# A change to a kernel

A Trainium2 kernel in raw Bass. Each change is traced through the code before it is run; then its result is given, and at the end why.

## The inputs

The reference program's inputs, by name, type and shape:

~~~text
x: float32 [4, 256, 256]
ctx_1024: float32 [4, 256, 128]
fside_BxSx2_0: float32 [4, 256, 2]
g_xattn: float32 [1]
g_ffn: float32 [1]
L0_xattn_Wq: float32 [256, 256]
L0_xattn_Wkv: float32 [128, 512]
L0_xattn_Wout: float32 [256, 256]
L0_xattn_bout: float32 [256]
L0_ffn_router_weight: float32 [64, 256]
L0_ffn_gate_up_proj: float32 [64, 256, 192]
L0_ffn_down_proj: float32 [64, 96, 256]
~~~

## The kernel

This version passes the check below. Parts that the changes do not touch are left out, as marked.

~~~python
from contextlib import ExitStack
import concourse.bass as bass
from concourse import mybir
P = 128
F32 = mybir.dt.float32
BF16 = mybir.dt.bfloat16
U32 = mybir.dt.uint32
I32 = mybir.dt.int32
ALU = mybir.AluOpType
ACT = mybir.ActivationFunctionType
AX = mybir.AxisListType
PARTS = 64
# ... lines 13 to 18 stand in the diff
TOPK = 8
TWO_PI = 6.283185307179586
PI_F = 3.1415925
MAGIC = 12582912.0
def need(eng, sem, value):
    if isinstance(value, int) and value <= 0:
        return
    eng.wait_ge(sem, value)
def hold(eng, sem, value):
    eng.wait_ge(sem, value)
    eng.nop(nofuse=True)
class Links:
    def __init__(self, eng, sem, base):
        self.eng, self.sem, self.base, self.n = eng, sem, base, 0
    def link(self, ins):
        self.n += 1
        ins.then_inc(self.sem, 1)
        hold(self.eng, self.sem, self.base + self.n)
# ... lines 37 to 39 left out
def flamingo(nc, x, ctx_1024, fside_BxSx2_0, g_xattn, g_ffn, L0_xattn_Wq, L0_xattn_Wkv, L0_xattn_Wout,
             L0_xattn_bout, L0_ffn_router_weight, L0_ffn_gate_up_proj, L0_ffn_down_proj, out):
    B, N, D = x.shape
    CD = ctx_1024.shape[2]
    HD = 8
    H = D // HD
    T = B * N
    NT = T // P
    TB = N // P
    G = H // 4
    E, _, I2 = L0_ffn_gate_up_proj.shape
    I = I2 // 2
    C = P
    DC = D // P
    ROW = D + E + 4
    ID = D + E
    ITEMS = B * G
    SCALE = float(HD) ** -0.5
    NSC = TB * TOPK
# ... lines 59 to 69 left out
    with ExitStack() as ctx:
        arena = (nc.sbuf_base + 63) // 64 * 64
        top = [arena]
        def at(name, shape, dt, offset):
            return nc.alloc_sbuf_tensor_at(name, shape, dt, offset=offset)
        def sb(name, shape, dt):
            n = 4 if dt != BF16 else 2
            for s in shape[1:]:
                n *= s
            here = top[0]
            top[0] = (here + n + 31) // 32 * 32
            return at(name, shape, dt, here)
        def sem(name):
            return ctx.enter_context(nc.semaphore(name))
# ... lines 84 to 86 left out
        gu_base = top[0]
        wgu = sb("wgu", [P, E, DC * I2], F32)
        late = gu_base + LATE * DC * I2 * 4
        end_of_weights = top[0]
        top[0] = late
        qsp = sb("qsp", [P, 2 * TB * H * PARTS], BF16)
# ... lines 93 to 106 stand in the diff
        identb = sb("identb", [P, P], BF16)
        before = sb("before", [P, P], BF16)
        onesb = sb("onesb", [P, P], BF16)
        onesr = sb("onesr", [1, P], F32)
        slot0 = sb("slot0", [P, TB * E], F32)
        slot_i = sb("slot_i", [P, TB * E], I32)
        ids = sb("ids", [P, NT], I32)
        half_neg = sb("half_neg", [P, NT], F32)
        gates = sb("gates", [P, 4], F32)
        wrT = sb("wrT", [P, DC, E], F32)
# ... lines 117 to 123 stand in the diff
        logit = sb("logit", [P, TB, E], F32)
        best = sb("best", [P, TB, 8], F32)
# ... lines 126 to 132 left out
        wrec = sb("wrec", [P, TB], F32)
        place = sb("place", [P, TB, E], F32)
# ... lines 135 to 140 stand in the diff
        ctxT = sb("ctxT", [P, N], F32)
        wq = sb("wq", [P, DC * D], F32)
        wkv = sb("wkv", [P, 2 * D], F32)
        otsb = sb("otsb", [P, 2, N], F32)
        attn = sb("attn", [P, TB, D], F32)
        attnT = sb("attnT", [P, DC, N], F32)
        xT = sb("xT", [P, DC, N], F32)
        wout = sb("wout", [P, DC * D], F32)
# ... lines 149 to 153 left out
        rden = sb("rden", [P, TB, 4], F32)
        stat1 = sb("stat1", [P, NT, 6], F32)
# ... lines 156 to 161 stand in the diff
        ye = sb("ye", [P, RING, D], F32)
        xeT = sb("xeT", [P, 2, DC * C], F32)
        hsb = sb("hsb", [P, 2, I], F32)
# ... lines 165 to 170 stand in the diff
        ang_at = late - 4 * NT * CD - 4 * D - 6 * NT * 4 * 4
        ang, turns, red, cosr, over = (at(f"angle{i}", [P, NT, 4], F32, ang_at + i * NT * 4 * 4) for i in range(5))
        zrow = at("zrow", [P, ROW], F32, (ang_at - 4 * ROW) // 32 * 32)
        early = LATE - 8
        psT1 = psum("psT1", [P, 4 * N], BF16)
        psT2 = psum("psT2", [P, 4 * N], BF16)
        psS = [psum(f"psS{i}", [P, 2 * N], F32) for i in range(2)]
        psST = [psum(f"psST{i}", [P, 2 * N], F32) for i in range(2)]
        psO = psum("psO", [P, 2 * N], F32)
        psX = psum("psX", [P, 2 * N], F32)
# ... lines 181 to 187 left out
        acc_done = [sem(f"acc_done{a}") for a in range(ACCS)]
        slots_filled, acc_filled = sem("slots_filled"), sem("acc_filled")
# ... lines 190 to 201 left out
        s_full, max_done, mhi_done, m_ready = sem("s_full"), sem("max_done"), sem("mhi_done"), sem("m_ready")
        t2_full, qm_ready = sem("t2_full"), sem("qm_ready")
        st_full, exp_done, pv_done = sem("st_full"), sem("exp_done"), sem("pv_done")
# ... lines 205 to 212 stand in the diff
        xeT_full, xeT_ready, gu_full, sg_ready, h_ready = (
            sem("xeT_full"), sem("xeT_ready"), sem("gu_full"), sem("sg_ready"), sem("h_ready"))
        hT_full, hT_ready, y_full, ye_ready = sem("hT_full"), sem("hT_ready"), sem("y_full"), sem("ye_ready")
        fin_in = [sem(f"fin_in{a}") for a in range(ACCS)]
# ... lines 217 to 236 stand in the diff
        def use(region, b, name):
            if region == "pro":
                return prep.index(name)
            if region == "first":
                return len(prep) + FIRST.index(name)
            if region == "middle":
# ... lines 243 to 249 left out
        def item(region, b, g, back):
            if region == "tail" and g >= back:
                return None
            if g >= back:
                return b, g - back
            return None if region == "first" else (b - 1, g - back + G)
# ... lines 256 to 262 left out
        def _(sp):
            sp.dma_start(xall[:], xf).then_inc(x_in, 16)
            sp.dma_start(pos[:], posf).then_inc(small_in, 16)
            sp.dma_start(wq[:], L0_xattn_Wq.rearrange("(p c) n -> p (c n)", c=DC)).then_inc(wproj_in, 16)
# ... lines 267 to 269 left out
            sp.dma_start(gates[:, 0:1], g_xattn.partition_broadcast(P)).then_inc(small_in, 16)
            sp.dma_start(gates[:, 1:2], g_ffn.partition_broadcast(P)).then_inc(small_in, 16)
            sp.dma_start(wout[:], L0_xattn_Wout.rearrange("(p c) n -> p (c n)", c=DC)).then_inc(wproj_in, 16)
            sp.dma_start(bout[:], L0_xattn_bout.rearrange("(a n) -> a n", a=1)).then_inc(wproj_in, 16)
            sp.wait_ge(zrow_ready, 1)
            sp.dma_start(slots.rearrange("(e c) r -> c e r", c=C),
                         zrow[:].unsqueeze(1).to_broadcast([P, E, ROW])).then_inc(slots_filled, 16)
# ... lines 277 to 279 left out
            for a in range(ACCS):
                sp.dma_start(acc[a].rearrange("(t p) d -> p t d", p=P),
                             zrow[:, 0:D].unsqueeze(1).to_broadcast([P, NT + 1, D])).then_inc(acc_filled, 16)
# ... lines 283 to 289 left out
            sp.wait_ge(slots_filled, 16)
            sp.wait_ge(acc_filled, 16 * ACCS)
            load_gu(early // 8)
            sp.wait_ge(pv_done, ITEMS)
            sp.wait_ge(qm_ready, ITEMS)
            for i in range(early // 8 + 1, E // 8):
                load_gu(i)
            sp.wait_ge(scattered, 16 * NSC * B)
            def load_slots(e, r):
                sp.dma_start(xe[:, r, :], slots[bass.ds(e * C, C), :]).then_inc(xe_in[r], 16)
            for r in range(RING):
                load_slots(r, r)
            with sp.Fori(1, E // RING) as it:
                for r in range(RING):
                    sp.wait_ge(acc_done[r % ACCS], 16 * (2 * it + r // ACCS - 1))
                    load_slots(it * RING + r, r)
            for a in range(ACCS):
                sp.wait_ge(acc_done[a], 16 * (E // ACCS))
# ... lines 308 to 310 left out
            for h in range(2):
                sp.wait_ge(out_ready, h + 1)
                sp.dma_start(of[:, h * 4:h * 4 + 4, :], xall[:, h * 4:h * 4 + 4, :]).then_inc(out_done, 16)
            sp.wait_ge(out_done, 32)
        @block.tensor
        def _(pe):
# ... lines 317 to 323 left out
            def do(region, b, name):
# ... lines 325 to 342 left out
                elif name == "attnT":
                    for t in range(TB):
                        for c in range(DC):
                            last = pe.transpose(psX[:, (c * TB + t) * P:(c * TB + t + 1) * P], attn[:, t, c::DC], identf[:])
                elif name == "wout":
                    for t in range(TB):
                        pe.matmul(psX[:, t * D:(t + 1) * D], onesr[:], bout[:], start=True, stop=False)
                        for c in range(DC):
                            last = pe.matmul(psX[:, t * D:(t + 1) * D], attnT[:, c, t * P:(t + 1) * P],
                                             wout[:, c * D:(c + 1) * D], start=False, stop=(c == DC - 1))
                elif name == "ynT":
# ... lines 354 to 360 stand in the diff
                            last = pe.matmul(psX[:, t * E:(t + 1) * E], xT[:, c, t * P:(t + 1) * P], wrT[:, c, :],
                                             start=(c == 0), stop=(c == DC - 1))
                elif name == "rank":
                    pe.wait_ge(chosen_ready, b)
                    pe.matmul(psX[:, 0:E], before[:], chosenb[:, 0, :], start=True, stop=False)
                    pe.matmul(psX[:, 0:E], onesb[:], seen[:], start=False, stop=True)
                    pe.matmul(psX[:, E:2 * E], before[:], chosenb[:, 1, :], start=True, stop=False)
# ... lines 368 to 370 left out
            def t1(b, g, par):
                if g == 0:
                    pe.wait_ge(split_done, 2 * (b + 1))
                need(pe, qk_ready, b * G + g)
                for src, o in ((qsp, 0), (ksp, 2 * N)):
                    for ct in range(2):
                        for t in range(TB):
                            col = par * (TB * H * PARTS) + t * H * PARTS + (4 * g + 2 * ct) * PARTS
# ... lines 379 to 392 stand in the diff
                    for t in range(TB):
                        col = par * (TB * H * PARTS) + t * H * PARTS + (4 * g + 2 * ct) * PARTS
# ... lines 395 to 410 stand in the diff
                if g == 0:
                    pe.wait_ge(v_ready, b + 1)
                for kc in range(TB):
                    for j in range(4):
                        last = pe.matmul(psO[32 * j:32 * j + 32, 0:N],
                                         vaug[:, kc, (4 * g + j) * VCOLS:(4 * g + j + 1) * VCOLS],
                                         probs[:, g % 2, (2 * j + kc) * N:(2 * j + kc + 1) * N],
                                         start=(kc == 0), stop=(kc == TB - 1))
                last.then_inc(pv_done, 1)
            def ot(region, b, g, bi, gi):
                bank_x(region, b, f"ot{g}")
                pe.wait_ge(ot_ready, bi * G + gi + 1)
                for t in range(TB):
# ... lines 424 to 461 stand in the diff
                do("pro", -1, name)
            pe.wait_ge(pads, 3)
            t1(0, 0, 0)
            def batch(region, b):
# ... lines 466 to 472 stand in the diff
            pe.wait_ge(psx_free, BASE_TAIL + len(TAIL))
            for s in (*wd_in, *wgu_in):
                pe.wait_ge(s, 16)
            def to_cols(e, par, r, rounds):
                pe.wait_ge(xe_in[r], 16 * rounds)
                need(pe, xeT_ready, e - 1)
                for c in range(DC):
# ... lines 480 to 488 left out
            def turn_h(e, par):
                pe.wait_ge(h_ready, e + 1)
                need(pe, hT_ready, e - 1)
                pe.transpose(bank_hT[par][0:I, 0:C], hsb[:, par, :], identf[:]).then_inc(hT_full, 1)
# ... lines 493 to 496 left out
            def estep(s, k, it=0):
                first, final = isinstance(s, int) and s < 1, isinstance(s, int) and s > E - 3
# ... lines 499 to 516 left out
        def _(act):
# ... lines 518 to 525 left out
            act.activation(gates[:, 2:4], gates[:, 0:2], ACT.Tanh).then_inc(gates_ready, 1)
            def take_ctx(b):
                act.copy(ctxc[:], ctxall[:, bass.ds(b * TB, TB), :]).then_inc(ctxc_ready, 1)
            def do(region, b, name):
                if name in ("wout", "logit", "rank"):
                    return
                act.wait_ge(psx_full, use(region, b, name) + 1)
                if name in ("xnT", "ynT"):
                    act.copy(xT[:].rearrange("p c n -> p (c n)"), psX[:]).then_inc(psx_free, 1)
                elif name == "ctxT":
                    act.copy(ctxT[:], psX[:, 0:N]).then_inc(psx_free, 1)
                elif name == "q":
                    need(act, q_rot, b + 1)
# ... lines 539 to 544 stand in the diff
                elif name == "attnT":
                    act.copy(attnT[:].rearrange("p c n -> p (c n)"), psX[:]).then_inc(psx_free, 1)
            def evac_qk(n, slot):
                act.wait_ge(t1_full, n + 1)
                act.copy(qk[:, slot, :], psT1[:]).then_inc(qk_ready, 1)
            def expo(b, g, j):
                act.wait_ge(st_full, b * H + 4 * g + j + 1)
                if j == 0:
                    need(act, pv_done, b * G + g - 1)
                act.activation(probs[:, g % 2, j * 2 * N:(j + 1) * 2 * N], psST[j % 2][:], ACT.Exp,
                               scale=SCALE).then_inc(exp_done, 1)
            def evac_ot(b, g):
                act.wait_ge(pv_done, b * G + g + 1)
                act.copy(otsb[:, g % 2, :], psO[:, 0:N]).then_inc(ot_ready, 1)
            def copy_v(b):
                act.wait_ge(v_staged, TB * (b + 1))
                act.copy(vaug[:].rearrange("p t (h c) -> p (t h) c", c=VCOLS)[:, :, 0:HD],
                         vstage[:].rearrange("p t (h d) -> p (t h) d", d=HD)).then_inc(v_ready, 1)
            def weights_of(b):
                act.wait_ge(nbest_ready, b)
                for t in range(TB):
# ... lines 566 to 595 stand in the diff
            for name in prep:
                do("pro", -1, name)
            evac_qk(0, 0)
            def batch(region, b):
# ... lines 600 to 606 stand in the diff
            weights_of(B)
            def silu(e, par):
                act.wait_ge(gu_full, e + 1)
                need(act, h_ready, e - 1)
                act.activation(sg[:, par, :], bank_gu[par][:, 0:I], ACT.Silu).then_inc(sg_ready, 1)
            def weigh(e, r, rounds):
                act.wait_ge(y_full, e + 1)
                need(act, acc_done[r % ACCS], 16 * (2 * rounds + r // ACCS - 1))
                act.activation(ye[:, r, :], bank_y[r % 2][:, 0:D], ACT.Copy,
                               scale=xe[:, r, bass.ds(D + e, 1)]).then_inc(ye_ready, 1)
# ... lines 617 to 631 left out
        def _(dve):
# ... lines 633 to 650 left out
            dve.tensor_copy(wrT[:].rearrange("p c e -> p (c e)"), psO[:, 0:DC * E]).then_inc(wrT_ready, 1)
            dve.wait_ge(x_in, 16)
            with dve.Fori(0, NT) as t:
                dve.bn_stats(stat1[:, bass.ds(t, 1), :].rearrange("p a s -> p (a s)"),
                             xall[:, bass.ds(t, 1), :].rearrange("p a d -> p (a d)")).then_inc(stat_links, 1)
# ... lines 656 to 666 left out
            def split(b, what, part, links):
                src, dst = (qsb, qsp) if what == "q" else (ksb, ksp)
                size = TB * H * PARTS
                to = dst[:, bass.ds((b % 2) * size, size)].rearrange("p (n r d) -> p n r d", r=PARTS // HD, d=HD)
                v = src[:].rearrange("p (n d) -> p n d", d=HD)
                r = rest[:].rearrange("p (n d) -> p n d", d=HD)
                n = TB * H
                def spread(ap, k):
                    return ap.unsqueeze(2).to_broadcast([P, n, k, HD])
                if part == 0:
                    dve.wait_ge(q_rot if what == "q" else k_rot, b + 1)
                    if what == "q":
                        links.link(dve.tensor_copy(to[:, :, 0:3, :], spread(v, 3)))
                    else:
                        dve.tensor_copy(to[:, :, 4:6, :], spread(v, 2))
                        links.link(dve.tensor_copy(to[:, :, 0, :], v))
                elif part == 1:
                    links.link(dve.tensor_tensor(r, v, to[:, :, 0, :], ALU.subtract))
                elif part == 2:
                    links.link(dve.tensor_copy(to[:, :, 3:5, :] if what == "q" else to[:, :, 1:4:2, :], spread(r, 2)))
                else:
                    dve.tensor_tensor(to[:, :, 5 if what == "q" else 2, :], r, to[:, :, 3, :],
                                      ALU.subtract).then_inc(split_done, 1)
            SPLIT_LINKS = 6
            SPLIT = {4: [("q", 0), ("q", 1)], 5: [("q", 2), ("q", 3)], 6: [("k", 0), ("k", 1)], 7: [("k", 2), ("k", 3)]}
            def row_max(b, g, j):
                dve.wait_ge(s_full, b * H + 4 * g + j + 1)
                if j == 0:
                    need(dve, m_ready, b * G + g - 1)
                dve.tensor_reduce(nmax[:, g % 2, :, j], psS[j % 2][:].rearrange("p (t k) -> p t k", t=TB), AX.X, ALU.max,
                                  negate=True).then_inc(max_done, 1)
            def store_max(b, g):
                size = TB * H * PARTS
                to = qsp[:, bass.ds((b % 2) * size, size)].rearrange("p (t h r) -> p t h r", t=TB, r=PARTS)
                to = to[:, :, 4 * g:4 * g + 4, :]
                dve.wait_ge(max_done, b * H + 4 * g + 4)
                dve.tensor_copy(to[:, :, :, PROD], nmax[:, g % 2]).then_inc(mhi_done, 1)
                dve.wait_ge(mhi_done, b * G + g + 1)
# ... lines 705 to 711 stand in the diff
                o = psX[:, 0:2 * P].rearrange("p (t j c) -> p t j c", t=TB, j=4)
                dve.reciprocal(rden[:], o[:, :, :, DEN]).then_inc(rden_done, 1)
                dve.wait_ge(rden_done, bi * G + gi + 1)
                dve.tensor_tensor(attn[:, :, gi * 32:(gi + 1) * 32].rearrange("p t (j d) -> p t j d", d=HD),
                                  o[:, :, :, 0:HD], rden[:].unsqueeze(3).to_broadcast([P, TB, 4, HD]),
                                  ALU.mult).then_inc(psx_free, 1)
            LN_LINKS, ROUTE_LINKS = 2, 11
            def residual(region, b):
                n = use(region, b, "wout")
                mine = xall[:, bass.ds((b - 1) * TB, TB), :]
                dve.wait_ge(psx_full, n + 1)
                dve.scalar_tensor_tensor(mine, psX[:].rearrange("p (t d) -> p t d", t=TB), gates[:, 2:3], mine,
                                         ALU.mult, ALU.add).then_inc(psx_free, 1)
                hold(dve, psx_free, n + 1)
                L = Links(dve, ln_links, (b - 1) * LN_LINKS)
                for t in range(TB):
                    last = dve.bn_stats(stat2[:, t, :], xall[:, bass.ds((b - 1) * TB + t, 1), :].rearrange("p a d -> p (a d)"))
                L.link(last)
                for t in range(TB):
                    last = dve.bn_aggr(mv2[:, t, :], stat2[:, t, :])
                L.link(last)
# ... lines 733 to 741 stand in the diff
                n = use(region, b, "logit")
                dve.wait_ge(psx_full, n + 1)
                dve.tensor_copy(logit[:].rearrange("p t e -> p (t e)"), psX[:, 0:TB * E]).then_inc(psx_free, 1)
                hold(dve, psx_free, n + 1)
                for t in range(TB):
                    last = dve.max(best[:, t, :], logit[:, t, :])
                L.link(last)
                dve.tensor_scalar(nbest[:], best[:, :, 0], -1.0, None, ALU.mult).then_inc(nbest_ready, 1)
                for t in range(TB):
                    last = dve.match_replace(cut[:, t, :], best[:, t, :], logit[:, t, :], -3.0e38)
                L.link(last)
                L.link(dve.tensor_tensor(chosen[:], cut[:], logit[:], ALU.not_equal))
                dve.tensor_copy(chosenb[:], chosen[:]).then_inc(chosen_ready, 1)
            def assign(region, b, L):
                dve.wait_ge(expl_ready, b)
# ... lines 757 to 764 stand in the diff
                dve.tensor_scalar(drop[:], rank, float(C), 2.0 * E * C, ALU.is_ge, ALU.mult)
                L.link(dve.tensor_tensor(place[:], rank, slot0[:].rearrange("p (t e) -> p t e", t=TB), ALU.add))
                dve.tensor_tensor(place[:], place[:], drop[:], ALU.max).then_inc(psx_free, 1)
                dve.wait_ge(psx_free, n + 1)
                L.link(dve.scalar_tensor_tensor(place[:], place[:], 1.0, chosen[:], ALU.add, ALU.mult))
# ... lines 770 to 813 stand in the diff
            links = Links(dve, split_links, 0)
            for what in ("q", "k"):
                for part in range(4):
                    split(0, what, part, links)
            assert links.n == SPLIT_LINKS, links.n
            def batch(region, b):
                links = Links(dve, split_links, (b + 1) * SPLIT_LINKS)
                route = Links(dve, route_links, (b - 1) * ROUTE_LINKS)
# ... lines 822 to 828 stand in the diff
            second_norm(B)
            choose("tail", B, route)
            assign("tail", B, route)
            def evac_xT(e, par):
                dve.wait_ge(xeT_full, e + 1)
                need(dve, gu_full, e - 1)
                dve.tensor_copy(xeT[:, par, :], bank_xT[par][:, 0:DC * C]).then_inc(xeT_ready, 1)
            def times_up(e, par):
                dve.wait_ge(sg_ready, e + 1)
                need(dve, hT_full, e - 1)
                dve.tensor_tensor(hsb[:, par, :], bank_gu[par][:, I:I2], sg[:, par, :], ALU.mult).then_inc(h_ready, 1)
# ... lines 840 to 854 left out
            with dve.Fori(0, LOOPS) as it:
                for k in range(3, RING + 3):
# ... lines 857 to 872 stand in the diff
            pool.wait_ge(pool_links, 1)
            pool.iota(zrow[:, ID:ID + 1].bitcast(I32), [[0, 1]], base=T, channel_multiplier=1).then_inc(zrow_ready, 1)
            pool.memset(identf[:], 0.0).then_inc(pool_links, 1)
            pool.memset(before[:], 0.0).then_inc(pool_links, 1)
            pool.wait_ge(pool_links, 3)
            pool.affine_select(out=identf[:], in_=identf[:], compare_op=ALU.not_equal, fill=1.0, base=0,
# ... lines 879 to 886 left out
            pool.tensor_copy(identb[:], identf[:]).then_inc(consts, 1)
            q16 = qsp[:].rearrange("p (n r) -> p n r", r=PARTS)
            k16 = ksp[:].rearrange("p (n r) -> p n r", r=PARTS)
            pool.memset(q16[:, :, PROD:PARTS].bitcast(F32), 0.0).then_inc(pads, 1)
            pool.memset(k16[:, :, MAXROWS:PARTS].bitcast(F32), 0.0)
            pool.memset(k16[:, :, PROD:MAXROWS], 1.0).then_inc(pads, 1)
# ... lines 893 to 899 left out
            pool.memset(rows[:, :, ID:ROW], 0.0).then_inc(rows_ready, 1)
            pool.wait_ge(stats1, 1)
            pool.tensor_scalar(rstd1[:], mv1[:, :, 1], 1e-5, None, ALU.add).then_inc(pool_links, 1)
# ... lines 903 to 905 left out
            def rotate(region, b, what):
# ... lines 907 to 914 left out
                L = Links(pool, rope_links, (b + 1) * 2 + (0 if what == "q" else 1))
# ... lines 916 to 922 left out
                for o in range(2):
                    s = sinT[:, bass.ds((b + 1) * TB, TB), o::2].unsqueeze(2).to_broadcast([P, TB, H, HD // 2])
                    vo = buf[:].rearrange("p (t h f a) -> p t h f a", t=TB, h=H, a=2)[:, :, :, :, 1 - o]
                    ro = rt2[:].rearrange("p (t h f a) -> p t h f a", t=TB, h=H, a=2)[:, :, :, :, o]
                    last = pool.tensor_tensor(ro, vo, s, ALU.mult)
                L.link(last)
                pool.tensor_tensor(buf[:], rt[:], rt2[:], ALU.add).then_inc(done, 1)
            def root(b):
                pool.wait_ge(stats2, b)
# ... lines 932 to 949 stand in the diff
                if region != "last":
                    rotate(region, b, "q")
                    rotate(region, b, "k")
# ... lines 953 to 958 stand in the diff
            def add_rows(e, r, rounds):
                pool.wait_ge(ye_ready, e + 1)
                hold(pool, acc_done[r % ACCS], 16 * (2 * rounds + r // ACCS))
                pool.indirect_dma_start(out=acc[r % ACCS],
# ... lines 963 to 968 stand in the diff
_INS = ["x", "ctx_1024", "fside_BxSx2_0", "g_xattn", "g_ffn", "L0_xattn_Wq", "L0_xattn_Wkv", "L0_xattn_Wout",
        "L0_xattn_bout", "L0_ffn_router_weight", "L0_ffn_gate_up_proj", "L0_ffn_down_proj"]
def kernel(**inputs):
# ... lines 972 to 977 left out
    for name in _INS:
        a = _np.ascontiguousarray(inputs[name])
        arrays[f"in_{name}"] = a
        args.append(nc.dram_tensor(f"in_{name}", a.shape, _mybir.dt.from_np(a.dtype), kind="ExternalInput").ap())
# ... lines 982 to 986 left out
~~~

## The check

Each version is built for the chip and then run in the instruction-level simulator with its race detector on. The run must end, and the outputs must be finite and agree with the reference within bounds. A version can fail by a data race, a semaphore race, a deadlock, NaN or inf, wrong values, a read of memory that it has not written, or a refusal by the build. The simulator fills memory that was never written with NaN and refuses most reads of bytes that still belong to an earlier tile.

## Change 1, to the kernel above

~~~diff
--- before.py
+++ after.py
@@ -13,6 +13,7 @@
 PROD = 48
 MAXROWS = 50
 VCOLS = 32
+LAG = 4
 DEN = 8
 ACCS = 4
 RING = 8
@@ -93,14 +94,11 @@
         ksp = sb("ksp", [P, 2 * TB * H * PARTS], BF16)
         probs = sb("probs", [P, 2, 4 * 2 * N], F32)
         vaug = sb("vaug", [P, TB, H * VCOLS], F32)
-        qk = sb("qk", [P, 2, 4 * N], BF16)
-        qm = sb("qm", [P, 2 * N], BF16)
-        vstage = sb("vstage", [P, TB, D], F32)
+        qk = sb("qk", [P, 4, 4 * N], BF16)
+        qm = sb("qm", [P, 2, 2 * N], BF16)
         qsb = sb("qsb", [P, TB * D], F32)
         ksb = sb("ksb", [P, TB * D], F32)
-        rt = sb("rt", [P, TB * D], F32)
-        rt2 = sb("rt2", [P, TB * D], F32)
-        assert top[0] <= end_of_weights
+        assert top[0] <= end_of_weights, (top[0], end_of_weights)
         top[0] = end_of_weights
         xall = sb("xall", [P, NT, D], F32)
         identf = sb("identf", [P, P], F32)
@@ -117,7 +115,6 @@
         stat2 = sb("stat2", [P, TB, 6], F32)
         mv2 = sb("mv2", [P, TB, 2], F32)
         rstd2 = sb("rstd2", [P, TB], F32)
-        ybuf = sb("ybuf", [P, TB, D], F32)
         wbuf = sb("wbuf", [P, TB, E], F32)
         rows = sb("rows", [P, TB, ROW], F32)
         idx = sb("idx", [P, TB, TOPK], U32)
@@ -135,6 +132,9 @@
         drop = sb("drop", [P, TB, E], F32)
         best8 = sb("best8", [P, TB, TOPK], F32)
         shared = top[0]
+        rt = sb("rt", [P, TB * D], F32)
+        vstage = sb("vstage", [P, TB, D], F32)
+        rt2 = sb("rt2", [P, TB * D], F32)
         rest = sb("rest", [P, TB * D], F32)
         xn = sb("xn", [P, TB, D], F32)
         ctxc = sb("ctxc", [P, TB, CD], F32)
@@ -156,6 +156,7 @@
         mv1 = sb("mv1", [P, NT, 2], F32)
         rstd1 = sb("rstd1", [P, NT], F32)
         end_attn = top[0]
+        print('ATT',end_attn, nc.sbuf_usable_end, shared)
         assert end_attn <= nc.sbuf_usable_end, (end_attn, nc.sbuf_usable_end)
         top[0] = shared
         xe = sb("xe", [P, RING, ROW], F32)
@@ -165,6 +166,7 @@
         sg = sb("sg", [P, 2, I], F32)
         hT = sb("hT", [P, 2, C], F32)
         assert top[0] <= nc.sbuf_usable_end
+        print('EXP',top[0])
         fin = [at(f"fin{a}", [P, NT, D], F32, arena + a * NT * D * 4) for a in range(ACCS)]
         ctxall = at("ctxall", [P, NT, CD], F32, late - 4 * NT * CD)
         rw = at("rw", [E, D], F32, late - 4 * NT * CD - 4 * D)
@@ -205,8 +207,8 @@
         ot_ready, rden_done, v_ready = sem("ot_ready"), sem("rden_done"), sem("v_ready")
         x1_ready, stats2, rstd2_ready, y_ready = sem("x1_ready"), sem("stats2"), sem("rstd2_ready"), sem("y_ready")
         ln_links, route_links = sem("ln_links"), sem("route_links")
-        nbest_ready, expl_ready, chosen_ready, w_ready, idx_ready = (
-            sem("nbest_ready"), sem("expl_ready"), sem("chosen_ready"), sem("w_ready"), sem("idx_ready"))
+        nbest_ready, expl_ready, chosen_ready, idx_ready = (
+            sem("nbest_ready"), sem("expl_ready"), sem("chosen_ready"), sem("idx_ready"))
         rows_ready = sem("rows_ready")
         scattered = sem("scattered")
         xe_in = [sem(f"xe_in{i}") for i in range(RING)]
@@ -217,20 +219,18 @@
         pool_links = sem("pool_links")
         fin_links, out_ready, out_done = sem("fin_links"), sem("out_ready"), sem("out_done")
         prep = ["ctxT", "xnT", "q", "kv0", "kv1"]
-        SLOT = {0: (None, "ctxT"), 1: ("xnT", None), 2: ("q", "kv0"), 3: ("attnT", "kv1"), 4: ("wout", None),
-                5: (None, "ynT"), 6: (None, "logit"), 7: (None, "rank")}
+        SLOT = {0: (None, "ctxT"), 1: ("xnT", None), 2: ("q", None), 3: ("kv0", "kv1"), 4: ("attnT", "wout"),
+                5: (None, "ynT"), 6: ("logit", "rank"), 7: (None, None)}
         epi = ["attnT", "wout", "ynT", "logit", "rank"]
         def jobs_of(has_prep, has_epi, first):
             found = []
             for g in range(G):
-                for name in SLOT[g]:
-                    if name and (has_prep if name in prep else has_epi):
-                        found.append(name)
-                if not (first and g < 3):
-                    found.append(f"ot{g}")
+                own = [n if n and (has_prep if n in prep else has_epi) else None for n in SLOT[g]]
+                ot = None if first and g < LAG else f"ot{g}"
+                found += [n for n in (own[0], ot, own[1]) if n]
             return found
         FIRST, MIDDLE, LAST = jobs_of(True, False, True), jobs_of(True, True, False), jobs_of(False, True, False)
-        TAIL = ["ot0", "ot1", "ot2", *epi]
+        TAIL = [*(f"ot{g}" for g in range(LAG)), *epi]
         BASE1 = len(prep) + len(FIRST)
         BASE_LAST = BASE1 + (B - 2) * len(MIDDLE)
         BASE_TAIL = BASE_LAST + len(LAST)
@@ -354,7 +354,7 @@
                     pe.wait_ge(y_ready, b)
                     for t in range(TB):
                         for c in range(DC):
-                            last = pe.transpose(psX[:, (c * TB + t) * P:(c * TB + t + 1) * P], ybuf[:, t, c::DC], identf[:])
+                            last = pe.transpose(psX[:, (c * TB + t) * P:(c * TB + t + 1) * P], rows[:, t, c:D:DC], identf[:])
                 elif name == "logit":
                     for t in range(TB):
                         for c in range(DC):
@@ -379,14 +379,16 @@
                             last = pe.transpose(psT1[:, o + ct * N + t * P:o + ct * N + (t + 1) * P],
                                                 src[:, bass.ds(col, P)], identb[:])
                 last.then_inc(t1_full, 1)
-            def logits(b, g, j):
-                a, ct = 64 * (j % 2), j // 2
-                need(pe, max_done, b * H + 4 * g + j - 1)
-                for t in range(TB):
-                    last = pe.matmul(psS[j % 2][:, t * N:(t + 1) * N],
-                                     qk[a:a + PROD, g % 2, ct * N + t * P:ct * N + (t + 1) * P],
-                                     qk[a:a + PROD, g % 2, 2 * N + ct * N:2 * N + (ct + 1) * N], start=True, stop=True)
-                last.then_inc(s_full, 1)
+            def logits(b, g, ct):
+                need(pe, max_done, b * H + 4 * g + 2 * ct)
+                for t in range(TB):
+                    for j in range(2):
+                        a = 64 * j
+                        last = pe.matmul(psS[j][:, t * N:(t + 1) * N],
+                                         qk[a:a + PROD, g % 4, ct * N + t * P:ct * N + (t + 1) * P],
+                                         qk[a:a + PROD, g % 4, 2 * N + ct * N:2 * N + (ct + 1) * N], start=True, stop=True)
+                        if t == TB - 1:
+                            last.then_inc(s_full, 1)
             def t2(b, g, par):
                 hold(pe, m_ready, b * G + g + 1)
                 for ct in range(2):
@@ -395,16 +397,18 @@
                         last = pe.transpose(psT2[:, ct * N + t * P:ct * N + (t + 1) * P],
                                             qsp[:, bass.ds(col, P)], identb[:])
                 last.then_inc(t2_full, 1)
-            def shifted(b, g, j):
-                a, ct = 64 * (j % 2), j // 2
-                if j == 0:
+            def shifted(b, g, ct):
+                if ct == 0:
                     pe.wait_ge(qm_ready, b * G + g + 1)
-                need(pe, exp_done, b * H + 4 * g + j - 1)
+                need(pe, exp_done, b * H + 4 * g + 2 * ct)
                 for kc in range(TB):
-                    last = pe.matmul(psST[j % 2][:, kc * N:(kc + 1) * N],
-                                     qk[a:a + MAXROWS, g % 2, 2 * N + ct * N + kc * P:2 * N + ct * N + (kc + 1) * P],
-                                     qm[a:a + MAXROWS, ct * N:(ct + 1) * N], start=True, stop=True)
-                last.then_inc(st_full, 1)
+                    for j in range(2):
+                        a = 64 * j
+                        last = pe.matmul(psST[j][:, kc * N:(kc + 1) * N],
+                                         qk[a:a + MAXROWS, g % 4, 2 * N + ct * N + kc * P:2 * N + ct * N + (kc + 1) * P],
+                                         qm[a:a + MAXROWS, g % 2, ct * N:(ct + 1) * N], start=True, stop=True)
+                        if kc == TB - 1:
+                            last.then_inc(st_full, 1)
             def pv(b, g):
                 pe.wait_ge(exp_done, b * H + 4 * g + 4)
                 need(pe, ot_ready, b * G + g)
@@ -424,38 +428,32 @@
                     last = pe.transpose(psX[:, t * P:(t + 1) * P], otsb[:, gi % 2, t * P:(t + 1) * P], identf[:])
                 last.then_inc(psx_full, 1)
             def step(region, b, g):
-                one, two, three = (item(region, b, g, back) for back in (1, 2, 3))
+                one, two, three, four = (item(region, b, g, back) for back in range(1, LAG + 1))
                 new = region != "tail"
                 jobs = jobs_at(region, g)
                 if new:
                     pe.wait_ge(qk_ready, b * G + g + 1)
                     logits(b, g, 0)
-                    logits(b, g, 1)
+                if two:
+                    shifted(*two, 0)
                 if one:
                     t2(*one, one[0] % 2)
-                if jobs[0]:
-                    do(region, b, jobs[0])
-                if one:
-                    shifted(*one, 0)
-                if new:
-                    logits(b, g, 2)
-                if one:
-                    shifted(*one, 1)
-                if new:
-                    logits(b, g, 3)
-                if one:
-                    shifted(*one, 2)
-                    shifted(*one, 3)
-                if jobs[1]:
-                    do(region, b, jobs[1])
-                if two:
-                    pv(*two)
                 if new and g < G - 1:
                     t1(b, g + 1, b % 2)
                 elif new and region != "last":
                     t1(b + 1, 0, (b + 1) % 2)
+                if jobs[0]:
+                    do(region, b, jobs[0])
+                if new:
+                    logits(b, g, 1)
+                if two:
+                    shifted(*two, 1)
+                if four:
+                    ot(region, b, g, *four)
                 if three:
-                    ot(region, b, g, *three)
+                    pv(*three)
+                if jobs[1]:
+                    do(region, b, jobs[1])
             pe.wait_ge(wproj_in, 64)
             pe.wait_ge(wrT_ready, 1)
             for name in prep:
@@ -466,7 +464,7 @@
                 for g in range(G):
                     step(region, b, g)
             regions(pe, batch)
-            for g in range(3):
+            for g in range(LAG):
                 step("tail", B, g)
             for name in epi:
                 do("tail", B, name)
@@ -539,6 +537,7 @@
                     act.copy(qsb[:], psX[:]).then_inc(psx_free, 1)
                 elif name in ("kv0", "kv1"):
                     t = int(name[2])
+                    need(act, v_ready, b + 1)
                     act.copy(vstage[:, t, :], psX[:, D:2 * D]).then_inc(v_staged, 1)
                     need(act, k_rot, b + 1)
                     act.copy(ksb[:, t * D:(t + 1) * D], psX[:, 0:D]).then_inc(psx_free, 1)
@@ -566,30 +565,31 @@
                     last = act.activation(expl[:, t, :], logit[:, t, :], ACT.Exp, bias=nbest[:, t:t + 1])
                 last.then_inc(expl_ready, 1)
             def step(region, b, g):
-                one, two = item(region, b, g, 1), item(region, b, g, 2)
+                two, three = item(region, b, g, 2), item(region, b, g, 3)
                 new = region != "tail"
                 jobs = jobs_at(region, g)
                 if g == 0 and region in ("first", "middle"):
                     take_ctx(b + 1)
-                if one:
-                    expo(*one, 0)
+                if two:
+                    expo(*two, 0)
+                    expo(*two, 1)
+                if new and g < G - 1:
+                    evac_qk(b * G + g + 1, (g + 1) % 4)
+                elif new and region != "last":
+                    evac_qk(b * G + G, 0)
                 if jobs[0]:
                     do(region, b, jobs[0])
-                if one:
-                    for j in range(1, 4):
-                        expo(*one, j)
+                if two:
+                    expo(*two, 2)
+                    expo(*two, 3)
+                if three:
+                    evac_ot(*three)
                 if jobs[1]:
                     do(region, b, jobs[1])
-                if two:
-                    evac_ot(*two)
-                if new and g == 1:
+                if new and g == 2:
                     copy_v(b)
-                if new and g == 7 and region != "first":
+                if g == 6 and region in ("middle", "last"):
                     weights_of(b)
-                if new and g < G - 1:
-                    evac_qk(b * G + g + 1, (g + 1) % 2)
-                elif new and region != "last":
-                    evac_qk(b * G + G, 0)
             act.wait_ge(ctx_in, 16)
             take_ctx(0)
             act.wait_ge(pads, 3)
@@ -600,7 +600,7 @@
                 for g in range(G):
                     step(region, b, g)
             regions(act, batch)
-            for g in range(3):
+            for g in range(LAG):
                 step("tail", B, g)
             do("tail", B, "attnT")
             do("tail", B, "ynT")
@@ -705,7 +705,7 @@
                 dve.tensor_tensor(to[:, :, :, PROD + 1], nmax[:, g % 2], to[:, :, :, PROD], ALU.subtract).then_inc(m_ready, 1)
             def evac_qm(b, g):
                 dve.wait_ge(t2_full, b * G + g + 1)
-                dve.tensor_copy(qm[:], psT2[:, 0:2 * N]).then_inc(qm_ready, 1)
+                dve.tensor_copy(qm[:, g % 2, :], psT2[:, 0:2 * N]).then_inc(qm_ready, 1)
             def norm(region, b, g, bi, gi):
                 n = use(region, b, f"ot{g}")
                 dve.wait_ge(psx_full, n + 1)
@@ -733,9 +733,9 @@
                 dve.tensor_scalar(mv2[:, :, 1], mv2[:, :, 1], 1e-5, None, ALU.add).then_inc(stats2, 1)
             def second_norm(b):
                 dve.wait_ge(rstd2_ready, b)
-                dve.wait_ge(rows_ready, b)
-                for t in range(TB):
-                    last = dve.tensor_scalar(ybuf[:, t, :], xall[:, bass.ds((b - 1) * TB + t, 1), :].rearrange("p a d -> p (a d)"),
+                need(dve, scattered, 16 * NSC * (b - 1))
+                for t in range(TB):
+                    last = dve.tensor_scalar(rows[:, t, 0:D], xall[:, bass.ds((b - 1) * TB + t, 1), :].rearrange("p a d -> p (a d)"),
                                              mv2[:, t, 0:1], rstd2[:, t:t + 1], ALU.subtract, ALU.mult)
                 last.then_inc(y_ready, 1)
             def choose(region, b, L):
@@ -757,8 +757,7 @@
                 L.link(dve.tensor_tensor(wbuf[:], expl[:], chosen[:], ALU.mult))
                 L.link(dve.tensor_reduce(wsum[:], wbuf[:], AX.X, ALU.add))
                 L.link(dve.reciprocal(wrec[:], wsum[:]))
-                dve.tensor_tensor(wbuf[:], wbuf[:], wrec[:].unsqueeze(2).to_broadcast([P, TB, E]),
-                                  ALU.mult).then_inc(w_ready, 1)
+                dve.tensor_tensor(rows[:, :, D:ID], wbuf[:], wrec[:].unsqueeze(2).to_broadcast([P, TB, E]), ALU.mult)
                 n = use(region, b, "rank")
                 dve.wait_ge(psx_full, n + 1)
                 rank = psX[:, 0:TB * E].rearrange("p (t e) -> p t e", t=TB)
@@ -770,44 +769,41 @@
                 for t in range(TB):
                     last = dve.max(best8[:, t, :], place[:, t, :])
                 L.link(last)
-                need(dve, scattered, 16 * NSC * (b - 1))
                 dve.tensor_scalar(idx[:], best8[:], 1.0, None, ALU.subtract).then_inc(idx_ready, 1)
                 L.link(dve.tensor_tensor(seen[:], seen[:], chosenb[:, 0, :], ALU.add))
                 L.link(dve.tensor_tensor(seen[:], seen[:], chosenb[:, 1, :], ALU.add))
                 assert L.n == ROUTE_LINKS, L.n
             def step(region, b, g, links, route):
-                one, three = item(region, b, g, 1), item(region, b, g, 3)
-                new = region != "tail"
+                one, four = item(region, b, g, 1), item(region, b, g, LAG)
+                new, more = region != "tail", region in ("first", "middle")
                 jobs = jobs_at(region, g)
                 if new:
                     row_max(b, g, 0)
+                    row_max(b, g, 1)
                 if one:
                     evac_qm(*one)
-                if g == 0 and region in ("first", "middle"):
+                if g == 0 and more:
                     normalise(b + 1)
+                if more:
+                    for what, part in SPLIT.get(g, [])[:2 if g == 7 else 1]:
+                        split(b + 1, what, part, links)
+                if "logit" in jobs:
+                    choose(region, b, route)
                 if new:
-                    row_max(b, g, 1)
+                    row_max(b, g, 2)
+                    row_max(b, g, 3)
+                    store_max(b, g)
+                if four:
+                    norm(region, b, g, *four)
                 if "wout" in jobs:
                     residual(region, b)
-                if new:
-                    row_max(b, g, 2)
-                if region in ("first", "middle"):
-                    for what, part in SPLIT.get(g, [])[:1]:
+                if "ynT" in jobs:
+                    second_norm(b)
+                if g == 7 and region in ("middle", "last"):
+                    assign(region, b, route)
+                if more:
+                    for what, part in SPLIT.get(g, [])[2 if g == 7 else 1:]:
                         split(b + 1, what, part, links)
-                if new:
-                    row_max(b, g, 3)
-                    store_max(b, g)
-                if region in ("first", "middle"):
-                    for what, part in SPLIT.get(g, [])[1:]:
-                        split(b + 1, what, part, links)
-                if g == 5 and "ynT" in jobs:
-                    second_norm(b)
-                if "logit" in jobs:
-                    choose(region, b, route)
-                if "rank" in jobs:
-                    assign(region, b, route)
-                if three:
-                    norm(region, b, g, *three)
             normalise(0)
             dve.wait_ge(gates_ready, 1)
             dve.wait_ge(pads, 3)
@@ -822,7 +818,7 @@
                 for g in range(G):
                     step(region, b, g, links, route)
             regions(dve, batch)
-            for g in range(3):
+            for g in range(LAG):
                 step("tail", B, g, None, None)
             route = Links(dve, route_links, (B - 1) * ROUTE_LINKS)
             residual("tail", B)
@@ -857,16 +853,17 @@
                     estep(it * RING + k, k)
             for s in range(LOOPS * RING + 3, E + 1):
                 estep(s, s)
+            L = Links(dve, fin_links, 0)
             for a in range(ACCS):
                 dve.wait_ge(fin_in[a], 32)
-            L = Links(dve, fin_links, 0)
-            for h in range(2):
-                f = [fin[a][:, 4 * h:4 * h + 4, :] for a in range(ACCS)]
-                dve.tensor_tensor(f[0], f[0], f[1], ALU.add)
-                L.link(dve.tensor_tensor(f[2], f[2], f[3], ALU.add))
-                L.link(dve.tensor_tensor(f[0], f[0], f[2], ALU.add))
-                dve.scalar_tensor_tensor(xall[:, 4 * h:4 * h + 4, :], f[0], gates[:, 3:4], xall[:, 4 * h:4 * h + 4, :],
-                                         ALU.mult, ALU.add).then_inc(out_ready, 1)
+                for h in range(2):
+                    mine = xall[:, 4 * h:4 * h + 4, :]
+                    last = dve.scalar_tensor_tensor(mine, fin[a][:, 4 * h:4 * h + 4, :], gates[:, 3:4], mine,
+                                                    ALU.mult, ALU.add)
+                    if a == ACCS - 1:
+                        last.then_inc(out_ready, 1)
+                if a < ACCS - 1:
+                    L.link(last)
         @block.gpsimd
         def _(pool):
             pool.memset(zrow[:], 0.0).then_inc(pool_links, 1)
@@ -932,18 +929,15 @@
                 pool.tensor_tensor(rstd2[:], mv2[:, :, 1], half_neg[:, 0:TB], ALU.pow).then_inc(rstd2_ready, 1)
             def scatter(b):
                 need(pool, scattered, 16 * NSC * (b - 1))
+                hold(pool, rows_ready, b)
+                pool.tensor_copy(rows[:, :, ID].bitcast(I32), ids[:, bass.ds((b - 1) * TB, TB)]).then_inc(rows_ready, 1)
+                pool.wait_ge(rows_ready, b + 1)
                 hold(pool, idx_ready, b)
-                pool.tensor_copy(rows[:, :, 0:D], ybuf[:])
-                pool.tensor_copy(rows[:, :, D:ID], wbuf[:])
-                pool.tensor_copy(rows[:, :, ID].bitcast(I32), ids[:, bass.ds((b - 1) * TB, TB)]).then_inc(rows_ready, 1)
-                hold(pool, rows_ready, b + 1)
                 for t in range(TB):
                     for k in range(TOPK):
                         pool.indirect_dma_start(out=slots, out_offset=bass.IndirectOffsetOnAxis(ap=idx[:, t, k:k + 1], axis=0),
                                                 in_=rows[:, t, :], in_offset=None, bounds_check=E * C - 1,
                                                 oob_is_err=False).then_inc(scattered, 16)
-            pool.wait_ge(slots_filled, 16)
-            pool.wait_ge(acc_filled, 16 * ACCS)
             rotate("pro", -1, "q")
             rotate("pro", -1, "k")
             def batch(region, b):
@@ -953,6 +947,8 @@
                 if region != "first":
                     root(b)
                     scatter(b)
+                else:
+                    pool.wait_ge(slots_filled, 16)
             regions(pool, batch)
             root(B)
             scatter(B)
@@ -963,6 +959,7 @@
                                         out_offset=bass.IndirectOffsetOnAxis(ap=xe[:, r, ID:ID + 1].bitcast(U32), axis=0),
                                         in_=ye[:, r, :], in_offset=None, bounds_check=T + P - 1, oob_is_err=True,
                                         compute_op=ALU.add).then_inc(acc_done[r % ACCS], 16)
+            pool.wait_ge(acc_filled, 16 * ACCS)
             with pool.Fori(0, E // RING) as it:
                 for r in range(RING):
                     add_rows(it * RING + r, r, it)
~~~

### Trace

1. Hunks in order.
- LAG = 4 is new. qk goes from 2 to 4 slots, qm from 1 to 2. vstage, rt and rt2 move to the shared area. ybuf is gone. Two prints are added.
- Semaphore w_ready goes.
- SLOT and jobs_of are rewritten: own[0], then ot, then own[1]. TAIL holds LAG ot jobs.
- PE: ynT reads rows. logits and shifted go in pairs over both banks of psS and psST. step is reordered, with shifted at lag 2, pv at lag 3 and ot at lag 4.
- ACT: v_ready is waited in kv, step is reordered, copy_v is at g 2, weights_of at g 6.
- DVE: qm slot, second_norm writes rows, assign writes rows and loses its scattered wait, step is reordered, the final sum is serial.
- Pool: scatter copies only ids, and the slots_filled and acc_filled waits move.

2. Sizes. The final stage splits xall as 4 + 4, so NT = 8. psX is [P, 2*N] F32 and holds TB*D. `attn[:, :, gi * 32:...]` and SPLIT keys up to 7 fit G = 8, H = 32, D = 256. With one bank per [P, 2*N] F32 tensor, N = 256, TB = 2, T = 1024, B = 4.

3. Space. In the weights area 3 × 2048 bytes leave, while qk adds 4096 and qm 1024: net −1024. Above, 6144 enter and ybuf's 2048 leave: +4096. The total to `end_attn` includes lines left out, so it cannot be formed. This stays a small open risk.

4. Does paired logits break a bank? For ct = 0 the order is t0 j0, t0 j1, t1 j0, t1 j1. Rows start at 0 for j0 and 64 for j1, with outputs in psS[0] and psS[1]. Two row tiles never share a bank, which the Trainium skill's PSUM page forbids. `need(pe, max_done, b * H + 4 * g + 2 * ct)` covers both banks' earlier readers. s_full rises for j0, then j1, and matmuls complete in program order, so row_max's `4 * g + j + 1` matches. shifted has the same form against exp_done.

5. Is a qk slot overwritten early? At step 5 evac_qk writes slot 6 % 4 = 2, last read by group 2. shifted of group 2 ran at step 4 (two = 2). The copy waits t1_full of t1(6), later in PE order than those matmuls. Closed. qm: at step 5 evac_qm writes slot 0 for group 4, whose last reader is shifted(2, ·) at step 4, ahead of t2(4). psT2: t2(4) follows shifted(3, 0), whose `qm_ready` wait means the copy of group 3 is done.

6. probs and psO. At step 5 expo(3) writes slot 1 after pv_done for group 1, run at step 4. pv(2) waits ot_ready for group 1, evacuated at ACT step 4. vaug: copy_v(b) at step 2 follows evac_ot of (b−1, 7), which waits for that pv. vstage: kv0 at step 3 waits v_ready b+1, raised at step 2. All close.

7. Does the early t1(b+1, 0) at step 7 lock? PE needs split_done 2*(b+2). DVE at step 7 runs row_max 0 and 1 (logits(7, 0) is PE's first work), evac_qm(6) (t2 precedes t1 on PE), then both k parts through `[:2 if g == 7 else 1]`. So the increment comes before row_max 2, and t1 proceeds.

8. psX order, in region middle with b = 1. The list for the late steps is: g 4 attnT, ot4, wout; g 5 ot5, ynT; g 6 logit, ot6, rank; g 7 ot7. PE's step agrees: jobs[0], ot, then jobs[1]. Each consumer frees once and counts are cumulative. For example, assign has `n = use(region, b, "rank")` and, after its own free, `dve.wait_ge(psx_free, n + 1)`.

9. Do DVE's consumers keep that order? Step 4: norm (ot4), then residual (wout): agrees. Step 5: norm (ot5), second_norm; ynT is drained by ACT. Step 6: choose (logit), norm (ot6): agrees. rank comes next on PE, at the end of step 6, after `pe.wait_ge(chosen_ready, b)`, which choose has raised.

10. Who drains rank? ACT returns at once for "rank" (`if name in ("wout", "logit", "rank"): return`). Only assign frees it, with `dve.tensor_tensor(place[:], place[:], drop[:], ALU.max).then_inc(psx_free, 1)`. assign formerly ran under `if "rank" in jobs`, before norm. Now it is called at `g == 7`, below `if four: norm(region, b, g, *four)`.

11. Run step 7 with b = 1. DVE passes row_max, store_max, then norm for ot7, four = (1, 3). norm begins `dve.wait_ge(psx_full, n + 1)` with n the index of ot7, so all transposes through ot7 must have finished. PE, after logits and shifted, calls ot, which first runs `bank_x(region, b, f"ot{g}")`. ot7's predecessor in psX is rank, whose free is in assign, behind norm on the same in-order DVE queue.

12. Can bank_x let PE through? Its body is left out. If it waits for psX's previous occupant to be freed, as its name and the cumulative psx_free point to, PE waits for DVE's assign, assign waits behind norm, and norm waits for PE: a cycle. If it did not wait, ot7 would overwrite rank's columns 0 to 2*E before assign reads them, and psx_free would be counted out of order. The guard reading is by far the likelier. The cycle depends on no timing.

13. Is it met earlier? Region first has no epilogue, so FIRST holds no rank and step 7 there is free. The middle region's first trip meets it. No other engine frees rank: pool waits in scatter on idx_ready, also from assign, and ACT has no rank work.

14. Remaining places. second_norm waits scattered for b−1 before writing rows, and idx is written later on the same queue, so the removed wait is covered. The ids copy holds rows_ready b. DMAs follow `hold(pool, idx_ready, b)`, and the linked DVE steps after the rows[:, :, D:ID] write come before idx. The pool's slots_filled wait in "first" precedes every scatter, and acc_filled precedes add_rows. The final sum links each accumulator's last add before the next. None fails before step 13's point.

15. Weighing. The psX cycle at the first middle step 7 is certain on every schedule if bank_x guards the bank. The unsummed space and an unguarded bank_x (a race) are lesser possibilities. The forecast is a hang, with PE at ot7's bank wait and DVE at norm's psx_full wait.

Verdict before the run: it deadlocks (chance of passing: 4 in 100).

### Result

The version deadlocked.

~~~text
DeadlockException: Deadlock detected!
simulate(): machine quiescent with 9 timeline(s) still parked — deadlock:
  Core 0: ACT waits for PE, PE waits for ACT.
  The program has branches, so an instruction said to be still to come may never run.
  Core 0: ACT is stuck at I-2909 (TensorCopy, kernel.py:557): pv_done (Sem154) is 12 and must be >= 13. PE I-823 (Matmult, kernel.py:419) adds 1 on each pass of its loop, and PE is stuck in that loop at I-1559; 18 more instructions would add to it.
  Core 0: PE is stuck at I-1559 (EventSemaphore, just before kernel.py:428): psx_free (Sem136) is 30 and must be >= 31. ACT I-2702 (TensorCopy, kernel.py:534) adds 1 on each pass of its loop, and ACT is stuck in that loop at I-2909; 39 more instructions would add to it.
  Core 0: SP is stuck at I-158 (EventSemaphore, just before kernel.py:284): ctxc_ready (Sem134) is 3 and must be >= 4. ACT I-2651 (TensorCopy, kernel.py:526) adds 1 on each pass of its loop, and ACT is stuck in that loop at I-2909.
  Core 0: DVE is stuck at I-4079 (Reciprocal, kernel.py:713): psx_full (Sem135) is 31 and must be >= 32. PE I-813 (Matmult, kernel.py:428) adds 1 on each pass of its loop, and PE is stuck in that loop at I-1559; 39 more instructions would add to it.
  Core 0: PL is stuck at I-4778 
~~~

## Trying a fix

Step 11 found it. PE at line 428 is ot7's bank wait: `psx_free` is 30, and the 31st is rank's, index 30, due from `assign`. DVE at line 713 is `norm` for ot7, wanting `psx_full` 32. ACT's `pv_done` 13 is pv(1, 4), behind PE's wait.

~~~diff
--- before.py
+++ after.py
@@ -794,4 +794,6 @@
                     row_max(b, g, 3)
                     store_max(b, g)
+                if g == 7 and region in ("middle", "last"):
+                    assign(region, b, route)
                 if four:
                     norm(region, b, g, *four)
@@ -800,6 +802,4 @@
                 if "ynT" in jobs:
                     second_norm(b)
-                if g == 7 and region in ("middle", "last"):
-                    assign(region, b, route)
                 if more:
                     for what, part in SPLIT.get(g, [])[2 if g == 7 else 1:]:
~~~

DVE now frees rank before it waits for ot7, the order in which PE fills psX. `assign` needs rank from PE's step 6 and `expl_ready` from ACT's `weights_of` at step 6; neither waits on ot7. The link count and the tail are unchanged. Later batches, the tail and the serial final sum have not run yet, so a race or wrong value hidden there is the main risk. Chance of passing: 80 in 100.

The patched version passed the check.

The run confirms that freeing rank before `norm` waits for ot7 ends the hang, and that later batches, the tail and the final sum, which the forecast had not seen run, hold under the check; the patched version was not run on a chip. It cures the fault without a new wait and keeps the rest of the change: only the placing of `norm` ahead of `assign` goes.

## Why change 1 failed

The deciding rule comes from the code and the counts of the message: a bank that holds one job at a time must be freed in the order in which it is filled. In the kernel before the change, `if "rank" in jobs:` called `assign` ahead of `if three:` with `norm`, which kept that order. A chip would likely hang too (not run): the hang page of the Trainium skill lists unsatisfiable semaphore waits as a cause, and its PSUM page calls the VectorE queue strict FIFO.

The trace in hindsight. The forecast was right, and steps 10 and 11 decided it. The counts put the hang in the first middle pass, as step 13 said. Step 12 rested on the left-out body of `bank_x`; PE's parked wait on psx_free settles that it guards the bank. Step 3's open space total did not stop the build. Step 13's word that Pool waits on idx_ready stays unconfirmed, as the message breaks off there. The patched version's pass agrees with step 14, which found no fault in the remaining places.

To carry over. When a change reorders jobs that take turns in one buffer, such as a PSUM bank, under cumulative full and free counts, list each consumer engine's calls step by step and check that they follow the producer's fill order, above all where a job's consumer moves to a later step.
